# A change to a kernel

A Trainium2 kernel in raw Bass. Each change is traced through the code before it is run; then its result is given, and at the end why.

## The inputs

From the reference program:

~~~python
kernel_name = 'mk_gnn_preln_d2_gnn_r32_1f9c1e'
~~~

The reference program's inputs, by name, type and shape:

~~~text
x: float32 [3125, 64]
src: int32 [53125]
dst: int32 [53125]
edge_attr_16: float32 [53125, 16]
L0_gnn_Wk: float32 [4, 16, 16]
L0_gnn_Wq: float32 [4, 16, 16]
L0_gnn_Wv: float32 [4, 16, 16]
L0_gnn_wk1_w: float32 [16, 16]
L0_gnn_wk1_b: float32 [16]
L0_gnn_wk2_w: float32 [16, 16]
L0_gnn_wk2_b: float32 [16]
L0_gnn_wkl_w: float32 [16, 16]
L0_gnn_wkl_b: float32 [16]
L0_gnn_wv1_w: float32 [16, 16]
L0_gnn_wv1_b: float32 [16]
L0_gnn_wv2_w: float32 [16, 16]
L0_gnn_wv2_b: float32 [16]
L0_gnn_wvl_w: float32 [16, 16]
L0_gnn_wvl_b: float32 [16]
L0_gnn_cen_w: float32 [64, 64]
L0_gnn_cen_b: float32 [64]
L0_gnn_out_w: float32 [64, 64]
L0_gnn_out_b: float32 [64]
L0_gnn_ln_g: float32 [64]
L0_gnn_ln_b: float32 [64]
L1_gnn_fc_w: float32 [512, 64]
L1_gnn_attn_l: float32 [8, 64]
L1_gnn_attn_r: float32 [8, 64]
L1_gnn_gat_bias: float32 [512]
L1_gnn_bn1_gamma: float32 [512]
L1_gnn_bn1_beta: float32 [512]
L1_gnn_w1: float32 [1024, 512]
L1_gnn_b1: float32 [1024]
L1_gnn_w2: float32 [64, 1024]
L1_gnn_b2: float32 [64]
L1_gnn_bn2_gamma: float32 [64]
L1_gnn_bn2_beta: float32 [64]
~~~

## The kernel

This version passes the check below. Parts that the changes do not touch are left out, as marked.

~~~python
from contextlib import ExitStack
import numpy as np
import concourse.bass as bass
from concourse import mybir
F32 = mybir.dt.float32
BF16 = mybir.dt.bfloat16
BF16 = mybir.dt.bfloat16
I32 = mybir.dt.int32
ALU = mybir.AluOpType
ACT = mybir.ActivationFunctionType
AXX = mybir.AxisListType.X
PE = mybir.EngineType.PE
DVE = mybir.EngineType.DVE
P = 128
B = 64
G = 4
# ... lines 17 to 19 left out
class Link:
    def __init__(self, eng, sem):
        self.eng, self.sem, self.base, self.n = eng, sem, 0, 0
# ... lines 23 to 26 left out
    def loop(self, start, it, per):
        self.base, self.n = it * per + start, 0
def upto(it, par, k=1):
    return it * (2 * k) + k * (par + 1)
# ... lines 31 to 34 left out
def blocks_of(nc, engine, blk, it, NB, groups=2):
# ... lines 36 to 40 left out
def banks(nc, st, name, shape):
    size = int(np.prod(shape[1:]))
# ... lines 43 to 48 left out
def masks(nc, E, sb, s_mask):
    E.ones = sb("ones", [P, P], F32)
    E.ident = sb("ident", [P, P], F32)
    E.identb = sb("identb", [P, P], BF16)
    E.notafter = sb("notafter", [P, P], BF16)
    E.after = sb("after", [P, P], F32)
    E.iota_i = sb("iota_i", [P, E.NT], I32)
    E.iota = sb("iota", [P, E.NT], F32)
def masks_pool(nc, pool, E, s_ones, s_mask):
    nc.gpsimd.memset(E.ones[:, :], 1.0).then_inc(s_ones, 1)
    pool.wait_ge(s_ones, 1)
    for out, cmp, way in ((E.ident, ALU.is_equal, 1), (E.after, ALU.is_gt, -1)):
        nc.gpsimd.affine_select(out=out[:, :], in_=E.ones[:, :], pattern=[[-way, P]], compare_op=cmp, fill=0.0,
                                base=0, channel_multiplier=way)
    nc.gpsimd.iota(E.iota_i[:, :], pattern=[[1, E.NT]], base=0, channel_multiplier=0).then_inc(s_mask, 1)
class Rank:
    def __init__(self, nc, sb, ps, sem, n):
        self.oh = sb(n + "_oh", [P, 2, 2, G, B], BF16)
        self.ohT = sb(n + "_ohT", [B, 2, G, P], BF16)
        self.Hb = sb(n + "_Hb", [B, 2, G, B], BF16)
        self.T = sb(n + "_T", [B, 2, 2, B], BF16)
        self.M = sb(n + "_M", [P, G, P], BF16)
        self.zero = sb(n + "_zero", [1, G * B], BF16)
        self.tmp = sb(n + "_tmp", [P, G, B], F32)
        self.posf = sb(n + "_posf", [P, G], F32)
        self.posi = sb(n + "_posi", [P, 3, G], I32)
        self.row = sb(n + "_row", [P, 2, G], I32)
        self.psH = ps(n + "_psH", [B, G, B], F32)
        self.psT = ps(n + "_psT", [B, B], F32)
        self.psHT = ps(n + "_psHT", [B, G, P], F32)
        self.psE = ps(n + "_psE", [P, G, P], F32)
        self.psL = ps(n + "_psL", [P, G, B], F32)
        self.oh_ready = sem(n + "_oh_ready")
        self.hist_ready = sem(n + "_hist_ready")
        self.T_ready = sem(n + "_T_ready")
        self.hT_ready = sem(n + "_hT_ready")
        self.ohT_ready = sem(n + "_ohT_ready")
# ... lines 86 to 92 stand in the diff
def onehot(nc, E, out, part, tile0, n=B):
    return nc.vector.tensor_tensor(out, bc(E.iota[:, None, 0:n], [P, G, n]),
                                   bc(part[:, bass.ds(tile0, G)][:, :, None], [P, G, n]), ALU.is_equal)
def rank_onehots_hi(nc, E, R, keys, tile0, par):
    onehot(nc, E, R.oh[:, par, 0], keys[0], tile0)
def rank_zero(nc, R, link):
    link(nc.vector.memset(R.zero[:, :], 0.0))
def rank_onehots_lo(nc, E, R, keys, tile0, par):
    onehot(nc, E, R.oh[:, par, 1], keys[1], tile0).then_inc(R.oh_ready, 1)
def rank_tensor_hist(nc, pe, E, R, par):
    I = E.identb[0:B, 0:B]
    pe.sem_inc(R.taken, 1)
    for k in (0, 1):
        nc.tensor.matmul(R.psT[:, :], I, R.T[:, par, k], start=(k == 0), stop=False)
    for j in range(G):
        nc.tensor.matmul(R.psH[:, j, :], R.oh[:, par, 0, j, :], R.oh[:, par, 1, j, :], start=True, stop=True)
        last = nc.tensor.matmul(R.psT[:, :], R.oh[:, par, 0, j, :], R.oh[:, par, 1, j, :], start=False, stop=(j == G - 1))
    last.then_inc(R.hist_ready, 1)
    for j in range(G):
        last = nc.tensor.matmul(R.psHT[:, j, :], R.oh[:, par, 0, j, :], E.identb[:, :], start=True, stop=True)
    last.then_inc(R.hT_ready, 1)
def rank_tensor_same(nc, pe, E, R, it, par):
    g1 = upto(it, par)
    pe.wait_ge(R.ohT_ready, g1)
    pe.wait_ge(R.M_ready, g1)
    for j in range(G):
        nc.tensor.matmul(R.psE[:, j, :], R.ohT[:, par, j, :], R.ohT[:, par, j, :], start=True, stop=False)
        last = nc.tensor.matmul(R.psE[:, j, :], E.identb[:, :], E.notafter[:, :], start=False, stop=True)
    last.then_inc(R.same_ready, 1)
def rank_tensor_next(nc, pe, E, R, it, par):
    g1 = upto(it, par)
    pe.wait_ge(R.oh_ready, g1 + 1)
    pe.wait_ge(R.T_ready, g1 + 1)
    rank_tensor_hist(nc, pe, E, R, 1 - par)
def rank_tensor_look(nc, pe, R, it, par):
    pe.wait_ge(R.look_free, upto(it, par))
# ... lines 129 to 138 stand in the diff
        last = nc.tensor.matmul(R.psL[:, j, :], R.M[:, j, :], R.oh[:, par, 1, j, :], start=False,
                                stop=(j == G - 1))
    last.then_inc(R.look_ready, 1)
def rank_scalar(nc, act, R, par, g1):
    act.wait_ge(R.hist_ready, g1)
    act.wait_ge(R.look_ready, g1)
    nc.scalar.activation(R.Hb[:, par], R.psH[:, :, :], ACT.Copy)
    act.wait_ge(R.hT_ready, g1)
    nc.scalar.activation(R.ohT[:, par], R.psHT[:, :, :], ACT.Copy).then_inc(R.ohT_ready, 1)
def rank_scalar_same(nc, act, R, it, par):
    g1 = upto(it, par)
    act.wait_ge(R.same_ready, g1)
    act.wait_ge(R.look_ready, g1 + 1)
    nc.scalar.activation(R.M[:, :, :], R.psE[:, :, :], ACT.Relu).then_inc(R.M_ready, 1)
def rank_positions(nc, link, R, par, pos):
    link(nc.vector.tensor_copy(R.T[:, par, 0], pos))
# ... lines 155 to 161 stand in the diff
    g1 = upto(it, par)
    dve.wait_ge(R.look_ready, g1 + 2)
    nc.vector.tensor_tensor(R.tmp[:, :, :], R.psL[:, :, :], R.oh[:, par, 1], ALU.mult).then_inc(R.look_free, 1)
    dve.wait_ge(R.look_free, g1 + 1)
    rank_onehots_lo(nc, E, R, keys, it * (2 * G) + (par + 2) * G, par)
    link(nc.vector.tensor_reduce(R.posf[:, :], R.tmp[:, :, :], AXX, ALU.add))
    if padoff is not None:
        link(nc.vector.tensor_tensor(R.posi[:, 0], R.posf[:, :], padoff[:, tiles(it, par)], ALU.add))
    else:
        link(nc.vector.tensor_copy(R.posi[:, 0], R.posf[:, :]))
    link(nc.vector.tensor_scalar(R.posi[:, 1], R.posi[:, 0], 127, None, ALU.bitwise_and))
    link(nc.vector.tensor_scalar(R.posi[:, 2], R.posi[:, 0], 7, None, ALU.arith_shift_right))
    dve.wait_ge(scattered[par], 64 * it + 64)
    nc.vector.scalar_tensor_tensor(R.row[:, par], R.posi[:, 1], float(NT), R.posi[:, 2],
                                   ALU.mult, ALU.add).then_inc(R.row_ready, 1)
def twice(nc, out, oh, E):
    return nc.tensor.matmul(out, oh.rearrange("p k c -> p (k c)"), E.identb[:, :], start=True, stop=True)
def onehot_twice(nc, E, out, part):
    return nc.vector.tensor_tensor(out, bc(E.iota[:, None, None, 0:B], [P, G, 2, B]),
                                   bc(part[:, :, None, None], [P, G, 2, B]), ALU.is_equal)
def look_up(nc, out, ohT, A, C, b):
    nc.tensor.matmul(out, ohT, A[:, bass.ds(b, 1), :], start=True, stop=False)
    return nc.tensor.matmul(out, ohT[0:B], C[:, bass.ds(b, 1), :], start=False, stop=True)
def split_keys(nc, link, keyf, keyi, hi, lo, ti):
    link(nc.vector.tensor_copy(keyf, keyi))
    link(nc.vector.tensor_scalar(ti, keyi, 6, None, ALU.arith_shift_right))
    link(nc.vector.tensor_copy(hi, ti))
    link(nc.vector.tensor_scalar(ti, keyi, B - 1, None, ALU.bitwise_and))
    link(nc.vector.tensor_copy(lo, ti))
def histogram_vector(nc, dve, E, H, hi, lo):
    def group(it, par):
        dve.wait_ge(H.counted, upto(it, par))
        for k, part in enumerate((hi, lo)):
            last = nc.vector.tensor_tensor(H.oh[:, par, k], bc(E.iota[:, None, 0:B], [P, G, B]),
                                           bc(part[:, tiles(it, par)][:, :, None], [P, G, B]), ALU.is_equal)
        last.then_inc(H.oh_ready, 1)
    with dve.Fori(0, H.n // (2 * G)) as it:
        for par in (0, 1):
            group(it, par)
def histogram_tensor(nc, pe, E, H):
    nc.tensor.matmul(H.ps[:, :], H.zero[:, 0:B], H.zero[:, 0:B], start=True, stop=False)
    with pe.Fori(0, H.n // (2 * G)) as it:
        for par in (0, 1):
            pe.wait_ge(H.oh_ready, upto(it, par))
# ... lines 206 to 227 left out
def base_vector(nc, dve, E, H, link, T0, blk):
    dve.wait_ge(H.done, 1)
    link(nc.vector.tensor_copy(H.c[:, 0], H.ps[:, :]))
    link(nc.vector.tensor_tensor_scan(H.c[:, 1], E.ones[0:B, 0:B], H.c[:, 0], 0.0, ALU.mult, ALU.add))
# ... lines 232 to 237 left out
    link(nc.vector.tensor_scalar(H.nt[:, 3:4], H.psb[:, 0:1], float(P), None, ALU.mult))
# ... lines 239 to 248 left out
NC = 7
# ... lines 250 to 254 left out
def layernorm(nc, dve, act, link, x, s, sq, s_var, s_sd, n):
# ... lines 256 to 259 left out
    link(nc.vector.tensor_scalar(mean, mean, 1.0 / D, None, ALU.mult))
    link(nc.vector.tensor_tensor(x, x, bc(mean[:, :, None], sh), ALU.subtract))
    link(nc.vector.tensor_tensor(sq, x, x, ALU.mult))
    link(nc.vector.tensor_reduce(r, sq, AXX, ALU.add))
    nc.vector.tensor_scalar(r, r, 1.0 / D, 1e-5, ALU.mult, ALU.add).then_inc(s_var, 1)
    dve.wait_ge(s_sd, n)
    link(nc.vector.reciprocal(r, r))
    link(nc.vector.tensor_tensor(x, x, bc(r[:, :, None], sh), ALU.mult))
def phase_nodes0(nc, E, a, sem):
    N, NB = E.N, E.NB
    CW = NC * B
    with ExitStack() as st:
        def tmp(name, shape, dt):
            return st.enter_context(nc.sbuf_tensor(name, shape, dt))
# ... lines 274 to 292 left out
        psQ = pst("n0_psQ", [P, NC, 68], F32)
        s_in, s_x, s_zero, s_link, s_var, s_sd, s_w, s_wc, s_M, s_q = (
            sem("n0_" + n) for n in ("in", "x", "zero", "link", "var", "sd", "w", "wc", "M", "q"))
        s_h, s_hs, s_T, s_Tc, s_tab, s_t1, s_rest, s_t2, s_third = (
            sem("n0_" + n) for n in ("h", "hs", "T", "Tc", "tab", "t1", "rest", "t2", "third"))
        s_taken = sem("n0_taken")
        H, D = 4, 16
        with nc.Block() as block:
# ... lines 301 to 314 left out
            def _(dve):
# ... lines 316 to 327 left out
                nc.vector.tensor_scalar(WQ[:, :], psQ[0:B, 0, :], 0.25, None, ALU.mult).then_inc(s_M, 1)
# ... lines 329 to 333 left out
                dve.wait_ge(s_T, 1)
                transposed()
                with dve.Fori(0, NB // NC) as c:
# ... lines 337 to 340 left out
                    nc.vector.tensor_tensor(rest[:, :, 2 * B:], psQ[:, :, :], t1[:, :, 2 * B:],
                                            ALU.subtract).then_inc(s_rest, 1)
                    dve.wait_ge(s_T, c + 2)
# ... lines 344 to 350 left out
            def _(act):
# ... lines 352 to 355 left out
                with act.Fori(0, NB // NC) as c:
# ... lines 357 to 363 left out
                    nc.scalar.activation(t1[:, :, 2 * B:], psQ[:, :, :], ACT.Copy).then_inc(s_t1, 1)
# ... lines 365 to 374 left out
            def _(pe):
# ... lines 376 to 381 left out
                nc.tensor.matmul(psQ[0:B, 0, :], bd[:, 2], M[:, :], start=True, stop=True).then_inc(s_q, 1)
                pe.wait_ge(s_M, 1)
                def transpose():
# ... lines 385 to 387 left out
                    last.then_inc(s_T, 1)
                pe.wait_ge(s_hs, 1)
                transpose()
                with pe.Fori(0, NB // NC) as c:
# ... lines 392 to 394 left out
                    for j in range(NC):
                        lhs = hT2[:, j].rearrange("p k c -> p (k c)")
                        nc.tensor.matmul(psKV[:, j, :], lhs, WKV[:, :], start=True, stop=True)
                        last = nc.tensor.matmul(psQ[:, j, :], lhs, WQ[:, :], start=True, stop=True)
# ... lines 399 to 401 left out
def phase_sort_src(nc, E, sem):
    NT, EF = E.NT, E.EF
    with ExitStack() as st:
        def tmp(name, shape, dt):
            return st.enter_context(nc.sbuf_tensor(name, shape, dt))
# ... lines 407 to 414 left out
        with ExitStack() as st2:
# ... lines 416 to 418 left out
            with nc.Block() as block:
# ... lines 420 to 424 left out
                def _(dve):
# ... lines 426 to 434 left out
                    link(nc.vector.tensor_scalar(pad[:, :], E.keyD[:, :], 0.0, 8388608.0, ALU.is_lt, ALU.mult))
# ... lines 436 to 439 left out
        R = Rank(nc, tmp, pst, sem, "RS")
# ... lines 441 to 445 left out
        s_DT, s_ohDT, s_kv, s_pay, s_link, s_taken, s_taken2 = (
            sem("es_" + k) for k in ("DT", "ohDT", "kv", "pay", "link", "taken", "taken2"))
        keys = (hiS, loS)
        def dst_transposed(par):
            for j in range(G):
                last = twice(nc, psDT[:, j], ohD[:, par, j], E)
            last.then_inc(s_DT, 1)
        with nc.Block() as block:
            @block.tensor
            def _(pe):
# ... lines 456 to 460 left out
                with pe.Fori(0, n) as it:
                    blocks = blocks_of(nc, PE, E.blkD, it, E.NB)
                    for par in (0, 1):
                        g1 = upto(it, par)
                        rank_tensor_same(nc, pe, E, R, it, par)
                        rank_tensor_look(nc, pe, R, it, par)
                        rank_tensor_next(nc, pe, E, R, it, par)
                        pe.wait_ge(s_ohDT, g1)
                        dst_transposed(1 - par)
                        pe.wait_ge(s_pay, g1)
                        pe.sem_inc(s_taken, 1)
                        for j in range(G):
                            b = blocks[par * G + j]
                            last = look_up(nc, psKV[:, j], ohDT[:, par, j], E.kvA, E.kvC, b)
                        last.then_inc(s_kv, 1)
                        rank_tensor_look_tile(nc, pe, R, it, par)
            @block.scalar
            def _(act):
                def group(par, g1):
                    rank_scalar(nc, act, R, par, g1)
                    act.wait_ge(s_DT, g1)
                    nc.scalar.activation(ohDT[:, par], psDT[:, :, :], ACT.Copy).then_inc(s_ohDT, 1)
                act.sem_inc(R.M_ready, 1)
                group(0, 1)
                with act.Fori(0, n) as it:
                    for par in (0, 1):
                        rank_scalar_same(nc, act, R, it, par)
                        group(1 - par, upto(it, par) + 1)
            @block.vector
            def _(dve):
                link = Link(dve, s_link)
                dve.sem_inc(R.look_free, 1)
                dve.sem_inc(s_pay, 1)
                def onehots(tile0, par):
                    onehot_twice(nc, E, ohD[:, par], E.loD[:, bass.ds(tile0, G)])
                    rank_onehots_hi(nc, E, R, keys, tile0, par)
                rank_zero(nc, R, link)
                onehots(0, 0)
                rank_onehots_lo(nc, E, R, keys, 0, 0)
                rank_positions(nc, link, R, 0, E.T0S[:, :])
                onehots(G, 1)
                rank_onehots_lo(nc, E, R, keys, G, 1)
                dve.wait_ge(R.hist_ready, 1)
                rank_positions(nc, link, R, 1, R.psT[:, :])
                with dve.Fori(0, n) as it:
# ... lines 506 to 513 stand in the diff
                        nc.vector.tensor_copy(pay[:, par, :, 2 * B:], KL[:, :, tiles(it, par)].rearrange("p k t -> p t k"))
                        dve.wait_ge(s_kv, g1)
                        for k in (0, 1):
                            w = sd[:, tiles(it, par), 2 + k * EF:2 + (k + 1) * EF]
                            last = nc.vector.tensor_tensor(
                                pay[:, par, :, k * B:(k + 1) * B].rearrange("p t (h j) -> p t h j", h=4),
                                psKV[:, :, k * B:(k + 1) * B].rearrange("p t (h j) -> p t h j", h=4),
                                bc(w[:, :, None, :], [P, G, 4, EF]), ALU.mult)
                        last.then_inc(s_pay, 1)
                        rank_rows(nc, dve, E, R, keys, link, it, par, NT, E.scatS, pad)
                    assert link.n == 2 * RANK_LINKS, link.n
            @block.gpsimd
            def _(pool):
                limit = pool.to_reg(P * NT - 1)
                with pool.Fori(0, n) as it:
                    for par in (0, 1):
                        pool.wait_ge(R.row_ready, upto(it, par))
                        pool.wait_ge(s_pay, upto(it, par) + 1)
                        pool.sem_inc(s_taken2, 1)
                        for j in range(G):
                            nc.gpsimd.indirect_dma_start(
                                out=E.ss_rows, out_offset=bass.IndirectOffsetOnAxis(ap=R.row[:, par, j:j + 1], axis=0),
                                in_=pay[:, par, j, :], in_offset=None,
                                bounds_check=limit, oob_is_err=False).then_inc(E.scatS[par], 16)
                for par in (0, 1):
                    pool.wait_ge(E.scatS[par], 64 * n + 64)
U = 4
FAR = 1.0e30
def phase_logits0(nc, E, sem):
    NT, RS, H = E.NT, E.RS, 4
    with ExitStack() as st:
        def tmp(name, shape, dt):
            return st.enter_context(nc.sbuf_tensor(name, shape, dt))
        def pst(name, shape):
            return banks(nc, st, name, shape)
# ... lines 549 to 556 stand in the diff
        s_used, s_keys, s_oh, s_T, s_ohT, s_q, s_link, s_taken = (
            sem("l0_" + k) for k in ("used", "keys", "oh", "T", "ohT", "q", "link", "taken"))
        n = NT // (U * G)
        assert NT % (U * G) == 0
        ss = E.ss.rearrange("p (t f) -> p t f", f=RS)
        def group(it, u):
            return bass.ds(it * (U * G) + u * G, G)
        with nc.Block() as block:
            @block.sync
            def _(sp):
                with sp.Fori(0, n) as it:
                    for u in range(U):
                        sp.wait_ge(s_used, it * U + u + 1)
                        sp.wait_ge(s_keys, it * U + u + 1)
                        sp.dma_start(rows[:, u], ss[:, group(it, u), :]).then_inc(s_in[u], 16)
                sp.wait_ge(s_used, U * (n - 1) + 1 + U)
                sp.wait_ge(s_keys, U * (n - 1) + 1 + U)
                sp.dma_start(rows[:, 0], ss[:, 0:G, :]).then_inc(s_in[0], 16)
                sp.wait_ge(s_used, U * (n - 1) + 2 + U)
                sp.wait_ge(s_keys, U * (n - 1) + 2 + U)
                sp.dma_start(rows[:, 1], ss[:, G:2 * G, :]).then_inc(s_in[1], 16)
                for u in range(U):
                    sp.wait_ge(s_in[u], 16 * n + 16 * (u < 2))
            @block.tensor
            def _(pe):
                def transposed(par):
                    for j in range(G):
                        last = twice(nc, psT[:, j], oh[:, par, j], E)
                    last.then_inc(s_T, 1)
                pe.sem_inc(s_q, 2)
                pe.wait_ge(s_oh, 1)
                transposed(0)
                with pe.Fori(0, n) as it:
                    blocks = blocks_of(nc, PE, E.blkS, it, E.NB, U)
                    for u in range(U):
                        par, g1 = u % 2, it * U + u + 1
                        pe.wait_ge(s_oh, g1 + 1)
                        pe.wait_ge(s_ohT, g1)
                        transposed(1 - par)
                        pe.wait_ge(s_used, g1 + U - 2)
                        pe.sem_inc(s_taken, 1)
                        for j in range(G):
                            b = blocks[u * G + j]
                            last = look_up(nc, psQ[par][:, j], ohT[:, par, j], E.qA, E.qC, b)
                        last.then_inc(s_q, 1)
            @block.scalar
            def _(act):
                act.sem_inc(s_keys, U)
                with act.Fori(0, n) as it:
                    for u in range(U):
                        par, g1 = u % 2, it * U + u + 1
                        act.wait_ge(s_T, g1)
                        act.wait_ge(s_q, g1)
                        nc.scalar.activation(ohT[:, par], psT[:, :, :], ACT.Copy).then_inc(s_ohT, 1)
                        act.wait_ge(s_in[u], 16 * it + 16)
                        nc.scalar.activation(E.keyS[:, group(it, u)], rows[:, u, :, 2 * B], ACT.Copy)
                        nc.scalar.activation(E.loS[:, group(it, u)], rows[:, u, :, 2 * B + 1], ACT.Copy).then_inc(s_keys, 1)
            @block.vector
            def _(dve):
                link = Link(dve, s_link)
                def onehots(u, par):
                    onehot_twice(nc, E, oh[:, par], rows[:, u, :, 2 * B + 1]).then_inc(s_oh, 1)
                dve.sem_inc(s_used, U)
                nc.vector.memset(E.loS[:, NT:], -1.0)
                link(nc.vector.memset(E.lg0[:, NT:], 0.0))
                for u in (0, 1):
# ... lines 623 to 641 stand in the diff
    with ExitStack() as st:
        def tmp(name, shape, dt=F32):
            return st.enter_context(nc.sbuf_tensor(n + name, shape, dt))
        def pst(name, shape):
            return banks(nc, st, n + name, shape)
        X = tmp("X", [Q, 4, H, P])
        up = tmp("up", [Q, 4, H, P])
        down = tmp("down", [Q, 4, H, P])
        K = tmp("K", [Q, 4, P])
        Rup = tmp("Rup", [Q, 4, P])
        Rdown = tmp("Rdown", [Q, 4, P])
        e1 = tmp("e1", [Q, 4, H])
        e2 = tmp("e2", [Q, 4, H])
        ends = tmp("ends", [H, 4, NT])
        same = tmp("same", [H, 4, NT])
        run = tmp("run", [H, 2, NT])
        carry = tmp("carry", [H, 2, NT])
        cq = tmp("cq", [Q, 2, 4, H])
        psX = [pst("psX0", [Q, P * 4]), pst("psX1", [Q, P * 4])]
        psE = [pst(f"psE{k}", [H, NT]) for k in range(4)]
        psMt = [pst("psMt0", [P, 4 * Q]), pst("psMt1", [P, 4 * Q])]
        psC = psMt[1][0:Q, 0:2 * 4 * H]
        s_X, s_Xc, s_link, s_ends, s_E, s_carry, s_C, s_M, s_Mt, s_sub, s_exp = (
            sem(n + k) for k in ("X", "Xc", "link", "ends", "E", "carry", "C", "M", "Mt", "sub", "exp"))
        HX = -(-H // 4)
        steps = [(c, k) for c in range(4) for k in range(HX + 1)]
        with nc.Block() as block:
            @block.tensor
            def _(pe):
                for i, (c, k) in enumerate(steps):
                    if i >= 2:
                        pe.wait_ge(s_Xc, i - 1)
                    if k < HX:
                        for h in range(4):
                            last = nc.tensor.matmul(psX[i % 2][:, h * P:(h + 1) * P], lg[:, c * Q:(c + 1) * Q, 4 * k + h],
                                                    E.ident[:, :], start=True, stop=True)
                    else:
# ... lines 679 to 703 left out
            def _(dve):
# ... lines 705 to 717 left out
                link(nc.vector.tensor_scalar(Rup[:, :, 1:P], Rup[:, :, 1:P], FAR, -FAR, ALU.mult, ALU.add))
# ... lines 719 to 734 left out
                link(nc.vector.tensor_tensor(same[:, 2, 1:NT], same[:, 0, 1:NT], same[:, 1, 1:NT], ALU.mult))
                link(nc.vector.tensor_tensor(same[:, 3, 0:NT - 1], same[:, 0, 1:NT], same[:, 1, 0:NT - 1], ALU.mult))
                link(nc.vector.tensor_scalar(same[:, 0], same[:, 0], FAR, -FAR, ALU.mult, ALU.add))
                link(nc.vector.tensor_scalar(same[:, 2, 1:NT], same[:, 2, 1:NT], FAR, -FAR, ALU.mult, ALU.add))
                link(nc.vector.tensor_scalar(same[:, 3, 0:NT - 1], same[:, 3, 0:NT - 1], FAR, -FAR, ALU.mult, ALU.add))
# ... lines 740 to 748 left out
                link(nc.vector.tensor_scalar(Rup[:, :, :], Rup[:, :, :], FAR, -FAR, ALU.mult, ALU.add))
                link(nc.vector.tensor_scalar(Rdown[:, :, :], Rdown[:, :, :], FAR, -FAR, ALU.mult, ALU.add))
# ... lines 751 to 768 left out
def phase_sum0(nc, E, sem):
    NT, RS, H = E.NT, E.RS, 4
    V = B + H
    with ExitStack() as st:
        def tmp(name, shape, dt):
            return st.enter_context(nc.sbuf_tensor(name, shape, dt))
        rows = tmp("a0_rows", [P, U, G, RS], F32)
# ... lines 776 to 782 left out
        with nc.Block() as block:
            @block.sync
            def _(sp):
                with sp.Fori(0, n) as it:
                    for u in range(U):
                        sp.wait_ge(s_val, it * U + u + 1)
                        sp.dma_start(rows[:, u], ss[:, bass.ds(it * (U * G) + u * G, G), :]).then_inc(s_in[u], 16)
                sp.wait_ge(s_val, U * (n - 1) + 1 + U)
                sp.dma_start(rows[:, 0], ss[:, 0:G, :]).then_inc(s_in[0], 16)
                sp.wait_ge(s_val, U * (n - 1) + 2 + U)
                sp.dma_start(rows[:, 1], ss[:, G:2 * G, :]).then_inc(s_in[1], 16)
# ... lines 794 to 806 left out
            def _(dve):
# ... lines 808 to 810 left out
                def values(tile0, u, par, loaded):
# ... lines 812 to 814 left out
                    nc.vector.tensor_copy(val[:, par, :, B:], E.lg0[:, sl, :])
                    yield
                    dve.wait_ge(s_in[u], loaded)
                    nc.vector.tensor_tensor(val[:, par, :, 0:B].rearrange("p t (h j) -> p t h j", h=H),
                                            rows[:, u, :, B:2 * B].rearrange("p t (h j) -> p t h j", h=H),
                                            bc(E.lg0[:, sl, :][:, :, :, None], [P, G, H, B // H]),
                                            ALU.mult).then_inc(s_val, 1)
# ... lines 822 to 825 left out
                with dve.Fori(0, n) as it:
                    blocks = blocks_of(nc, DVE, E.blkS, it, E.NB, U)
                    link.loop(0, it, U * (G - 1))
# ... lines 829 to 844 left out
                    assert link.n == U * (G - 1)
# ... lines 846 to 849 left out
def phase_nodes1(nc, E, a, sem):
    N, NB = E.N, E.NB
    CW = NC * B
    H = 4
    H1 = 8
    with ExitStack() as st:
        def tmp(name, shape, dt=F32):
            return st.enter_context(nc.sbuf_tensor("n1_" + name, shape, dt))
# ... lines 858 to 865 left out
        rows = tmp("rows", [1, 2, B])
# ... lines 867 to 884 left out
        psL = pst("psL", [B, 2 * H1])
        psE = pst("psE", [B, NC, 2 * H1])
        names = ("zero", "in", "link", "S", "G", "O", "z", "act", "soft", "ssp", "Y", "y", "var", "sd", "h", "at", "atc",
                 "L", "w", "hs", "T", "Tc", "E", "Ec", "b", "bc", "out", "taken", "x")
        (s_zero, s_in, s_link, s_S, s_G, s_O, s_z, s_act, s_soft, s_ssp, s_Y, s_y, s_var, s_sd, s_h, s_at, s_atc,
         s_L, s_w, s_hs, s_T, s_Tc, s_E, s_Ec, s_b, s_bc, s_out, s_taken, s_x) = (sem("n1_" + k) for k in names)
# ... lines 891 to 893 left out
        with nc.Block() as block:
            @block.sync
            def _(sp):
# ... lines 897 to 900 left out
                sp.dma_start(rows[:, 0], row(a["L0_gnn_out_b"])).then_inc(s_in, 16)
# ... lines 902 to 923 left out
            def _(pe):
# ... lines 925 to 932 left out
                for k in (0, 1):
                    for h in range(H1):
                        last = nc.tensor.matmul(psL[:, k * H1 + h:k * H1 + h + 1], fcw[:, h], attnT[:, k, h:h + 1],
# ... lines 936 to 955 left out
                with pe.Fori(0, n) as c:
# ... lines 957 to 959 left out
                    for j in range(NC):
                        nc.tensor.matmul(psY[:, j], ssp[:, j * B:(j + 1) * B], outw[:, :], start=True, stop=False)
                        last = nc.tensor.matmul(psY[:, j], E.ones[0:1, 0:B], rows[:, 1], start=False, stop=True)
                    last.then_inc(s_Y, 1)
                with pe.Fori(0, n) as c:
# ... lines 965 to 968 left out
                    last.then_inc(s_T, 1)
# ... lines 970 to 976 left out
            def _(act):
# ... lines 978 to 993 left out
                with act.Fori(0, n) as c:
                    nc.scalar.activation(hs[:, :, :], h1[:, bass.ds(c * NC, NC), 0:B], ACT.Copy).then_inc(s_hs, 1)
                    act.wait_ge(s_T, c + 1)
            @block.vector
            def _(dve):
# ... lines 999 to 1004 left out
                nc.vector.tensor_copy(WLR[:, :], psL[:, :]).then_inc(s_w, 1)
                dve.wait_ge(s_b, 1)
                nc.vector.scalar_tensor_tensor(rows[:, 1], psY[0:1, 0, :], -float(np.log(2.0)), rows[:, 0],
                                               ALU.mult, ALU.add).then_inc(s_bc, 1)
                dve.sem_inc(s_z, 1)
                def normal(c):
# ... lines 1011 to 1016 left out
                    nc.vector.tensor_tensor(E.acc0[0:B, ds], E.acc0[0:B, ds], r[:, :], ALU.mult).then_inc(s_G, 1)
                    link(nc.vector.scalar_tensor_tensor(z[:, ds], Sb[:, :], cols[:, 0:1], r[:, :], ALU.mult, ALU.mult))
# ... lines 1019 to 1023 left out
                with dve.Fori(0, n - 1) as c:
                    link.loop(3, c, 3)
                    normal(c + 1)
                    add(c)
                link.loop(3, n - 1, 3)
# ... lines 1029 to 1039 left out
                link(nc.vector.tensor_tensor(y, y, bc(lnrow[:, 0][:, None, :], [B, NB, B]), ALU.mult))
# ... lines 1041 to 1046 left out
                with dve.Fori(0, n) as c:
                    dve.wait_ge(s_T, c + 1)
# ... lines 1049 to 1054 left out
def phase_gather1(nc, E, sem):
    NT, H, W = E.NT, 8, B + 8
    with ExitStack() as st:
        def tmp(name, shape, dt=F32):
            return st.enter_context(nc.sbuf_tensor("g1_" + name, shape, dt))
# ... lines 1060 to 1062 left out
        ohT = tmp("ohT", [B, 2, G, P])
# ... lines 1064 to 1068 left out
        s_oh, s_T, s_ohT, s_r, s_lg, s_link, s_free, s_taken, s_taken2 = (
            sem("g1_" + k) for k in ("oh", "T", "ohT", "r", "lg", "link", "free", "taken", "taken2"))
        n = NT // (2 * G)
        hd = E.hg.rearrange("p (t f) -> p t f", f=W)
        with nc.Block() as block:
            @block.gpsimd
            def _(pool):
                with pool.Fori(0, n) as it:
                    for par in (0, 1):
                        pool.wait_ge(s_oh, upto(it, par))
                        pool.wait_ge(s_free, upto(it, par))
                        pool.wait_ge(s_lg, upto(it, par))
# ... lines 1081 to 1100 left out
            def _(pe):
                with pe.Fori(0, n) as it:
                    blocks = blocks_of(nc, PE, E.blkD, it, E.NB)
                    for par in (0, 1):
                        g1 = upto(it, par)
# ... lines 1106 to 1109 left out
                        last.then_inc(s_T, 1)
# ... lines 1111 to 1113 left out
                        for j in range(G):
                            b = blocks[par * G + j]
                            last = nc.tensor.matmul(psR[:, j], ohT[:, par, j], E.ertab[:, bass.ds(b, 1), :],
# ... lines 1117 to 1119 left out
            def _(act):
                act.sem_inc(s_ohT, 1)
                with act.Fori(0, n) as it:
                    for par in (0, 1):
                        act.wait_ge(s_T, upto(it, par))
                        nc.scalar.activation(ohT[:, par], psT[:, :, :], ACT.Copy).then_inc(s_ohT, 1)
            @block.vector
            def _(dve):
# ... lines 1128 to 1136 left out
                with dve.Fori(0, n) as it:
                    link.loop(0, it, 2)
                    for par in (0, 1):
# ... lines 1140 to 1144 left out
                        dve.wait_ge(s_r, upto(it, par))
                        dve.wait_ge(s_g[par], it * 64 + 64)
                        link(nc.vector.tensor_tensor(sum_[:, :, :], g[:, par, :, B:], psR[:, :, :], ALU.add))
                        nc.vector.scalar_tensor_tensor(E.lg1[:, tiles(it, par), :], sum_[:, :, :], 0.2, sum_[:, :, :],
                                                       ALU.mult, ALU.max).then_inc(s_lg, 1)
                    assert link.n == 2
def phase_sum1(nc, E, sem):
    NT, H, W = E.NT, 8, B + 8
    with ExitStack() as st:
        def tmp(name, shape, dt=F32):
            return st.enter_context(nc.sbuf_tensor("a1_" + name, shape, dt))
        rows = tmp("rows", [P, 2, G, W])
# ... lines 1157 to 1166 left out
        def product(par, j):
            return (val[:, par, j, 0:4].rearrange("p k (h c) -> p (k h) c", h=2), bc(rows[:, par, j, None, 0:B], [P, H, B]),
                    bc(val[:, par, j, 4, 0:H][:, :, None], [P, H, B]))
        with nc.Block() as block:
            @block.sync
            def _(sp):
                with sp.Fori(0, n) as it:
                    for par in (0, 1):
                        sp.wait_ge(s_val, upto(it, par))
                        sp.wait_ge(s_valA, upto(it, par))
                        sp.wait_ge(s_valP, upto(it, par))
                        sp.dma_start(rows[:, par], hd[:, tiles(it, par), :]).then_inc(s_in[par], 16)
                for s in (s_val, s_valA, s_valP):
                    sp.wait_ge(s, 2 * n + 1)
                sp.dma_start(rows[:, 0], hd[:, 0:G, :]).then_inc(s_in[0], 16)
# ... lines 1182 to 1184 left out
            def _(pe):
# ... lines 1186 to 1189 left out
                with pe.Fori(0, n) as it:
                    for par in (0, 1):
                        g1 = upto(it, par)
# ... lines 1193 to 1202 left out
            def _(act):
                def values(par, ez, loaded):
                    act.wait_ge(s_ez, ez)
                    act.wait_ge(s_in[par], loaded)
                    for j in of_act:
                        for h in range(H):
                            last = nc.scalar.activation(val[:, par, j, h // 2, (h % 2) * B:(h % 2 + 1) * B],
                                                        rows[:, par, j, 0:B], ACT.Copy,
# ... lines 1211 to 1213 left out
                with act.Fori(0, n) as it:
                    for par in (0, 1):
                        values(par, upto(it, par), 16 * it + 16)
                values(0, 2 * n + 1, 16 * n + 16)
            @block.gpsimd
            def _(pool):
                def values(par, ez, loaded):
                    pool.wait_ge(s_ez, ez)
                    pool.wait_ge(s_in[par], loaded)
                    for j in of_pool:
                        out, h, e = product(par, j)
                        last = nc.gpsimd.tensor_tensor(out, h, e, ALU.mult)
                    last.then_inc(s_valP, 1)
                pool.sem_inc(s_valP, 2)
                with pool.Fori(0, n) as it:
                    for par in (0, 1):
                        values(par, upto(it, par), 16 * it + 16)
                values(0, 2 * n + 1, 16 * n + 16)
            @block.vector
            def _(dve):
# ... lines 1234 to 1236 left out
                def values(tile0, par, free, loaded):
# ... lines 1238 to 1245 left out
                    for j in of_dve:
                        out, h, e = product(par, j)
                        last = nc.vector.tensor_tensor(out, h, e, ALU.mult)
                    last.then_inc(s_val, 1)
                def add(it, par, blocks):
                    dve.wait_ge(s_sum, upto(it, par) + 1)
# ... lines 1252 to 1260 left out
                    dve.wait_ge(s_acc, upto(it, par) + 2)
                dve.sem_inc(s_sum, 1)
                values(0, 0, None, 16)
                with dve.Fori(0, n) as it:
                    blocks = blocks_of(nc, DVE, E.blkD, it, E.NB)
                    link.loop(0, it, 2 * (G - 1))
                    for par in (0, 1):
                        values(it * (2 * G) + (par + 1) * G, 1 - par, upto(it, par), 16 * it + 16 * (par + 1))
                        add(it, par, blocks)
                    assert link.n == 2 * (G - 1)
def phase_dense1(nc, E, a, out, sem):
# ... lines 1272 to 1275 left out
    with ExitStack() as st:
        def tmp(name, shape, dt=F32):
            return st.enter_context(nc.sbuf_tensor("d_" + name, shape, dt))
# ... lines 1279 to 1316 left out
        with nc.Block() as block:
# ... lines 1318 to 1451 left out
            def _(dve):
# ... lines 1453 to 1458 left out
                def normalized(c, chunk, width):
                    for k in range(4):
# ... lines 1461 to 1463 left out
                        link(nc.vector.tensor_tensor(v, ps[k % 2][:, :], rb[:, k % 2], ALU.mult))
# ... lines 1465 to 1468 left out
                with dve.Fori(0, n - 1) as c:
                    link.loop(2, c, 4)
                    normalized(c, bass.ds(c, 1), CW)
                link.loop(2, n - 1, 4)
# ... lines 1473 to 1497 left out
def batchnorm_scale(nc, dve, link, mean, var, sd, scale, shift, gamma, beta, s_sd, s_sdd, n):
# ... lines 1499 to 1501 left out
    link(nc.vector.tensor_tensor(scale, sd, gamma, ALU.mult))
    link(nc.vector.tensor_tensor(shift, mean, scale, ALU.mult))
# ... lines 1504 to 1507 left out
        def tmp(name, shape, dt):
            return st.enter_context(nc.sbuf_tensor(name, shape, dt))
        def pst(name, shape, dt):
            return banks(nc, st, name, shape)
        H = Hist(nc, tmp, pst, sem, "D", NT0)
# ... lines 1513 to 1522 left out
        last = E.E - full * NT0
# ... lines 1524 to 1586 left out
def phase_nets(nc, E, sem):
# ... lines 1588 to 1590 left out
    with ExitStack() as st:
        def tmp(name, shape):
            return st.enter_context(nc.sbuf_tensor("e_" + name, shape, F32))
        U = tmp("U", [P, NT0 // G * P])
# ... lines 1595 to 1600 left out
        s_at, s_T, s_Tc, s_N, s_Nc, s_abs, s_exp, s_ln, s_ssp, s_W, s_Wc, s_b, s_link, s_taken = (
            sem("e_" + k) for k in ("at", "T", "Tc", "N", "Nc", "abs", "exp", "ln", "ssp", "W", "Wc", "b", "link", "taken"))
        n = NT0 // (NG * G)
        half = n // 4 * 2
        assert NT0 % (NG * G) == 0 and n % 2 == 0
        cuts = (slice(0, half * CW), slice(half * CW, n * CW))
        def two(it, par, k=0):
# ... lines 1608 to 1610 left out
        with nc.Block() as block:
            @block.tensor
            def _(pe):
                nc.tensor.matmul(psW[0][:, 0:P], E.ones[:, :], E.W2[:, :], start=True, stop=True).then_inc(s_b, 1)
                pe.sem_inc(s_N, 2)
                def transposed(par):
# ... lines 1617 to 1620 left out
                    last.then_inc(s_T, 1)
# ... lines 1622 to 1645 left out
            def _(act):
# ... lines 1647 to 1649 left out
                act.sem_inc(s_T, 2)
                attrs(0, 0)
                attrs(NG * G, 1)
                with act.Fori(0, n // 2) as it:
                    for par in (0, 1):
                        c1 = two(it, par)
                        act.wait_ge(s_T, c1 + 2)
# ... lines 1657 to 1668 left out
            def _(dve):
# ... lines 1670 to 1673 left out
                link(nc.vector.scalar_tensor_tensor(E.b2[:, :], psW[0][:, 0:P], -float(np.log(2.0)), E.b2[:, :],
                                                    ALU.mult, ALU.add))
                dve.sem_inc(s_Wc, 2)
                with dve.Fori(0, n // 2) as it:
                    for par in (0, 1):
                        dve.wait_ge(s_T, two(it, par) + 2)
# ... lines 1680 to 1698 left out
def phase_sort_dst(nc, E, sem):
    NT, NT0 = E.NT, E.NT0
    W = 2 * E.EF
    with ExitStack() as st:
        def tmp(name, shape, dt):
            return st.enter_context(nc.sbuf_tensor(name, shape, dt))
        def pst(name, shape, dt):
            return banks(nc, st, name, shape)
        R = Rank(nc, tmp, pst, sem, "RD")
        pay = tmp("payD", [P, 2, G, E.RD], F32)
        s_link, s_pay, s_taken = sem("s_linkD"), sem("s_payD"), sem("s_takenD")
        n = NT0 // (2 * G)
        keys = (E.hi0, E.lo0)
        with nc.Block() as block:
            @block.tensor
            def _(pe):
                pe.sem_inc(R.look_ready, 2)
                pe.wait_ge(R.oh_ready, 1)
                pe.wait_ge(R.T_ready, 1)
                rank_tensor_hist(nc, pe, E, R, 0)
                with pe.Fori(0, n) as it:
                    for par in (0, 1):
                        rank_tensor_same(nc, pe, E, R, it, par)
                        rank_tensor_look(nc, pe, R, it, par)
                        rank_tensor_next(nc, pe, E, R, it, par)
                        rank_tensor_look_tile(nc, pe, R, it, par)
            @block.scalar
            def _(act):
                act.sem_inc(R.M_ready, 1)
                rank_scalar(nc, act, R, 0, 1)
                with act.Fori(0, n) as it:
                    for par in (0, 1):
                        rank_scalar_same(nc, act, R, it, par)
                        rank_scalar(nc, act, R, 1 - par, upto(it, par) + 1)
                        act.wait_ge(E.scatD[par], 64 * it + 64)
                        nc.scalar.activation(pay[:, par, :, 0:2],
                                             E.key0[:, :, tiles(it, par)].rearrange("p k t -> p t k"), ACT.Copy)
                        nc.scalar.activation(pay[:, par, :, 2:E.RD].rearrange("p t c -> p t c"),
                                             E.X[:, bass.ds(it * (2 * G * W) + par * G * W, G * W)].rearrange(
                                                 "p (t c) -> p t c", c=W), ACT.Copy).then_inc(s_pay, 1)
            @block.vector
            def _(dve):
                link = Link(dve, s_link)
                dve.sem_inc(R.look_free, 1)
                rank_zero(nc, R, link)
                for par in (0, 1):
                    rank_onehots_hi(nc, E, R, keys, par * G, par)
                    rank_onehots_lo(nc, E, R, keys, par * G, par)
                    if par == 0:
                        rank_positions(nc, link, R, 0, E.T0D[:, :])
                dve.wait_ge(R.hist_ready, 1)
                rank_positions(nc, link, R, 1, R.psT[:, :])
# ... lines 1751 to 1757 stand in the diff
                    assert link.n == 2 * RANK_LINKS, link.n
            @block.gpsimd
            def _(pool):
                with pool.Fori(0, n) as it:
                    for par in (0, 1):
                        pool.wait_ge(R.row_ready, upto(it, par))
                        pool.wait_ge(s_pay, upto(it, par))
                        pool.sem_inc(s_taken, 1)
                        for j in range(G):
                            nc.gpsimd.indirect_dma_start(
                                out=E.sd_rows, out_offset=bass.IndirectOffsetOnAxis(ap=R.row[:, par, j:j + 1], axis=0),
                                in_=pay[:, par, j, :], in_offset=None).then_inc(E.scatD[par], 16)
                for par in (0, 1):
                    pool.wait_ge(E.scatD[par], 64 * n + 64)
def build(nc, a, out, dbg=None):
    E = Env()
    E.N, E.E, E.EF = a["x"].shape[0], a["src"].shape[0], a["edge_attr_16"].shape[1]
    E.NB = -(-E.N // B)
    per = 2 * G * P
    E.NT0 = -(-E.E // per) * 2 * G
    most = (E.NT0 * P + E.NB * (P - 1)) // P
    E.NT = -(-most // (4 * G)) * 4 * G
    E.RD = 2 + 2 * E.EF
    E.RS = 2 * B + 2
    sdt = nc.dram_tensor("by_dst", (P, E.NT * E.RD), F32, kind="Internal").ap()
    E.sd = sdt
    sst = nc.dram_tensor("by_src", (P, E.NT * E.RS), F32, kind="Internal").ap()
    E.ss = sst
    E.ss_rows = sst.rearrange("p (t f) -> (p t) f", f=E.RS)
    E.table1 = nc.dram_tensor("table1", (E.NB * B, B + 8), F32, kind="Internal").ap()
    E.hg = nc.dram_tensor("by_dst_h", (P, E.NT * (B + 8)), F32, kind="Internal").ap()
    E.sd_rows = sdt.rearrange("p (t f) -> (p t) f", f=E.RD)
    with ExitStack() as top:
        def sb(name, shape, dt):
            return top.enter_context(nc.sbuf_tensor(name, shape, dt))
        taken = []
        def sem(name):
            taken.append(nc.alloc_semaphore(name))
            return taken[-1]
        masks(nc, E, sb, None)
        E.T0D = sb("T0D", [B, B], F32)
        E.blkD = sb("blkD", [1, E.NT], I32)
        E.T0S = sb("T0S", [B, B], F32)
        E.blkS = sb("blkS", [1, E.NT], I32)
        E.loD = sb("loD", [P, E.NT + 2 * G], F32)
        E.keyD = sb("keyD", [P, E.NT], F32)
        E.srcI = sb("srcI", [P, E.NT + G], I32)
        E.x1 = sb("x1", [B, E.NB, B], F32)
        E.ertab = sb("ertab", [B, E.NB, 8], F32)
        E.scatD = [sem("scatD0"), sem("scatD1")]
        E.scatS = [sem("scatS0"), sem("scatS1")]
# ... lines 1809 to 1830 left out
        with ExitStack() as first:
# ... lines 1832 to 1843 left out
            with ExitStack() as st:
                sb2 = stack(st)
                E.lg0 = sb2("lg0", [P, E.NT + 2 * G, 4], F32)
# ... lines 1847 to 1849 left out
                phase_softmax(nc, E, sem, "m0_", E.lg0, E.keyS, 4, E.acc0[:, :])
# ... lines 1851 to 1879 left out
~~~

## The check

Each version is built for the chip and then run in the instruction-level simulator with its race detector on. The run must end, and the outputs must be finite and agree with the reference within bounds. A version can fail by a data race, a semaphore race, a deadlock, NaN or inf, wrong values, a read of memory that it has not written, or a refusal by the build. The simulator fills memory that was never written with NaN and refuses most reads of bytes that still belong to an earlier tile.

## Change 1, to the kernel above

~~~diff
--- before.py
+++ after.py
@@ -86,7 +86,6 @@
         self.same_ready = sem(n + "_same_ready")
         self.M_ready = sem(n + "_M_ready")
         self.look_ready = sem(n + "_look_ready")
-        self.before_ready = sem(n + "_before_ready")
         self.look_free = sem(n + "_look_free")
         self.row_ready = sem(n + "_row_ready")
         self.taken = sem(n + "_taken")
@@ -129,10 +128,9 @@
     nc.tensor.matmul(R.psL[:, :, :], R.zero[0:1, 0:P], R.zero[0:1, :], start=True, stop=False)
     for j in range(G):
         nc.tensor.matmul(R.psL[:, j, :], R.ohT[:, par, j, :], R.T[:, par, 0, :], start=False, stop=False)
-        last = nc.tensor.matmul(R.psL[:, j, :], R.ohT[:, par, j, :], R.T[:, par, 1, :], start=False, stop=False)
+        nc.tensor.matmul(R.psL[:, j, :], R.ohT[:, par, j, :], R.T[:, par, 1, :], start=False, stop=False)
         for i in range(j):
-            last = nc.tensor.matmul(R.psL[:, j, :], R.ohT[:, par, j, :], R.Hb[:, par, i, :], start=False, stop=False)
-    last.then_inc(R.before_ready, 1)
+            nc.tensor.matmul(R.psL[:, j, :], R.ohT[:, par, j, :], R.Hb[:, par, i, :], start=False, stop=False)
 def rank_tensor_look_tile(nc, pe, R, it, par):
     pe.wait_ge(R.M_ready, upto(it, par) + 1)
     for j in range(G):
@@ -155,7 +153,6 @@
     nc.vector.tensor_tensor(R.T[:, par, 1], pos, R.T[:, par, 0], ALU.subtract).then_inc(R.T_ready, 1)
 def rank_vector_next(nc, dve, R, link, it, par):
     dve.wait_ge(R.hist_ready, upto(it, par) + 1)
-    dve.wait_ge(R.before_ready, upto(it, par))
     rank_positions(nc, link, R, par, R.psT[:, :])
 RANK_LINKS = 1 + 4
 def rank_rows(nc, dve, E, R, keys, link, it, par, NT, scattered, padoff=None):
@@ -506,8 +503,6 @@
                     link.loop(3, it, 2 * RANK_LINKS)
                     for par in (0, 1):
                         g1 = upto(it, par)
-                        dve.wait_ge(R.hT_ready, g1)
-                        dve.wait_ge(s_DT, g1)
                         onehots(it * (2 * G) + (par + 2) * G, par)
                         rank_vector_next(nc, dve, R, link, it, par)
                         dve.wait_ge(E.scatS[par], 64 * it + 64)
@@ -549,8 +544,8 @@
         rows = tmp("l0_rows", [P, U, G, RS], F32)
         oh = tmp("l0_oh", [P, 2, G, 2, B], BF16)
         ohT = tmp("l0_ohT", [P, 2, G, P], BF16)
-        prod = tmp("l0_prod", [P, G, B], F32)
-        dot = tmp("l0_dot", [P, G, H], F32)
+        prod = tmp("l0_prod", [P, 2, G, B], F32)
+        dot = tmp("l0_dot", [P, 2, G, H], F32)
         psT = pst("l0_psT", [P, G, P])
         psQ = [pst(f"l0_psQ{k}", [P, G, B + H]) for k in (0, 1)]
         s_in = [sem(f"l0_in{u}") for u in range(U)]
@@ -623,19 +618,18 @@
                     dve.wait_ge(s_in[u], 16)
                     onehots(u, u)
                 with dve.Fori(0, n) as it:
-                    link.loop(1, it, 3 * U)
+                    link.loop(1, it, 2 * U)
                     for u in range(U):
                         par, g1 = u % 2, it * U + u + 1
-                        dve.wait_ge(s_T, g1)
                         dve.wait_ge(s_in[(u + 2) % U], 16 * it + 16 * (1 + (u + 2) // U))
                         onehots((u + 2) % U, par)
                         dve.wait_ge(s_q, g1 + 2)
-                        link(nc.vector.tensor_tensor(prod[:, :, :], rows[:, u, :, 0:B], psQ[par][:, :, 0:B], ALU.mult))
-                        link(nc.vector.tensor_reduce(dot[:, :, :], prod[:, :, :].rearrange("p t (h j) -> p t h j", h=H),
+                        link(nc.vector.tensor_tensor(prod[:, par], rows[:, u, :, 0:B], psQ[par][:, :, 0:B], ALU.mult))
+                        link(nc.vector.tensor_reduce(dot[:, par], prod[:, par].rearrange("p t (h j) -> p t h j", h=H),
                                                      AXX, ALU.add))
-                        link(nc.vector.tensor_tensor(E.lg0[:, group(it, u), :], dot[:, :, :], psQ[par][:, :, B:], ALU.add))
-                        dve.sem_inc(s_used, 1)
-                    assert link.n == 3 * U, link.n
+                        nc.vector.tensor_tensor(E.lg0[:, group(it, u), :], dot[:, par], psQ[par][:, :, B:],
+                                                ALU.add).then_inc(s_used, 1)
+                    assert link.n == 2 * U, link.n
 def phase_softmax(nc, E, sem, n, lg, key, H, sums):
     NT = E.NT
     Q = NT // 4
@@ -1751,7 +1745,6 @@
                 with dve.Fori(0, n) as it:
                     link.loop(3, it, 2 * RANK_LINKS)
                     for par in (0, 1):
-                        dve.wait_ge(R.hT_ready, upto(it, par))
                         rank_onehots_hi(nc, E, R, keys, it * (2 * G) + (par + 2) * G, par)
                         rank_vector_next(nc, dve, R, link, it, par)
                         rank_rows(nc, dve, E, R, keys, link, it, par, NT, E.scatD)
~~~

### Trace

Step 1. Hunks in order.
- `Rank.__init__`: semaphore `before_ready` goes.
- `rank_tensor_look`: the increment after the `R.T` and `R.Hb` matmuls into `psL` goes; the matmuls stay.
- `rank_vector_next`: the wait on `before_ready` goes; `R.T[:, par]` is rewritten after it.
- `phase_sort_src`, vector: waits on `R.hT_ready` and `s_DT` go, ahead of `onehots`, which writes `ohD[:, par]` and `R.oh[:, par, 0]`.
- `phase_logits0`: `prod` and `dot` get a parity dimension.
- `phase_logits0`, vector loop: the `s_T` wait goes, links drop from 3 to 2 per group, and `s_used` moves onto the last add.
- `phase_sort_dst`, vector: the `hT_ready` wait goes, ahead of `rank_onehots_hi`.

Step 2. `before_ready`. It covered the write of `R.T[:, par]` for group g1+2 against the PE reads of it in `rank_tensor_look` for group g1. Does the remaining `dve.wait_ge(R.hist_ready, upto(it, par) + 1)` cover this? The PE order within a trip is `rank_tensor_same`, `rank_tensor_look`, `rank_tensor_next`. The last of these runs `rank_tensor_hist` for group g1+1 and its `last.then_inc(R.hist_ready, 1)` brings the count to g1+1. The Trainium skill, on TensorE, states that matmuls start and complete in program order, so the look matmuls of group g1 are finished when the count arrives. At it=0, par=0 the wait is for 2, which is the hist of group 2, issued after look of group 1. At par=1 it is 3, after look of group 2. The histogram reads of `R.T[:, par]` for group g1 are earlier still. No printed line still uses the removed name. This removal is sound.

Step 3. `hT_ready` in `phase_sort_dst`, middle trips. `rank_onehots_hi` writes `R.oh[:, par, 0]` for group g1+2. The last PE reader of the old contents is `nc.tensor.matmul(R.psHT[:, j, :], R.oh[:, par, 0, j, :], ...)` of group g1, issued after the `hist_ready` increment. The preceding `rank_rows`, for group g1-1, waits `dve.wait_ge(R.look_ready, g1 + 2)` with its own g1, hence count g1+1 here. `pe.sem_inc(R.look_ready, 2)` starts the count at 2, so g1+1 means that group g1-1 has finished its look tile. PE issues that after `rank_tensor_next` of group g1-1, which contains the `psHT` matmuls of group g1. For g1 = 2 and upward the old wait is therefore implied, at it=5 as on the last trip.

Step 4. The same place on the first trip, it=0, par=0, g1=1. There is no preceding `rank_rows`. What has the Vector engine waited for?
- Its own links.
- `dve.wait_ge(R.hist_ready, 1)` ahead of the loop.

Then `rank_positions(nc, link, R, 1, R.psT[:, :])` runs, its printed ends touching `R.T[:, 1]` and `psT`, and the loop's first instruction writes `R.oh[:, 0, 0]`. On PE, `rank_tensor_hist(nc, pe, E, R, 0)` increments `hist_ready` on the last `psT` matmul, and only after that issues four matmuls reading `R.oh[:, 0, 0, j, :]` into `psHT`, ending with `hT_ready`. The count `hist_ready` = 1 says nothing about those four.

Could another edge close it? `T_ready` and `oh_ready` go from Vector to PE, the wrong way. `look_ready` is first awaited by Vector in `rank_rows`, which follows this write. `rank_scalar` waits on `hT_ready`, but Vector awaits nothing from ScalarE before the write. The link semaphore belongs to Vector alone. So the write for group 3 and the PE reads for group 1 are unordered, in the same SBUF bytes. The removed `dve.wait_ge(R.hT_ready, upto(it, par))`, with value 1, was the only printed edge. Time spent in `rank_positions` makes an actual overlap unlikely but gives no order.

Step 5. `phase_sort_src`. The loop start has the same shape: `dve.wait_ge(R.hist_ready, 1)`, `rank_positions` for parity 1, then `onehots(8, 0)`, which writes `ohD[:, 0]` and `R.oh[:, 0, 0]`. Lines 456 to 460, the PE prologue, are left out, so where it calls `dst_transposed(0)` and the first histogram is unseen. The histogram function is printed, however, and its `psHT` reads follow the `hist_ready` increment wherever it is called. The hole of step 4 therefore recurs for `R.oh`. For `ohD` on later trips, `dst_transposed(1 - par)` of trip g1-1 precedes `rank_tensor_look_tile` of that trip, so `look_ready` covers it as in step 3. For the first trip the unseen prologue decides.

Step 6. `phase_logits0`, the `s_T` wait. `onehots((u + 2) % U, par)` rewrites `oh[:, par]`, which PE reads in `transposed(par)` for group g1. For g1 of 2 or more, Vector's previous group waited `s_q` for g1+1. With `pe.sem_inc(s_q, 2)`, that means the look-up of group g1-1 is complete, and PE issued `transposed` for group g1 before it. Covered.

For g1 = 1, PE runs `pe.wait_ge(s_oh, 1)` then `transposed(0)`. Vector runs `onehots(0, 0)`, `onehots(1, 1)`, then in the loop waits `s_in[2]` for 16 and writes `oh[:, 0]`. That load needs `s_used` and `s_keys` at 3, both met by the initial increments of 4. No edge comes from PE. This is a second unordered pair, printed in full.

Step 7. The rest of `phase_logits0`. With `link(nc.vector.memset(E.lg0...))` the base is 1, and two links for each of four groups gives 8 per trip, matching the assertion. Is `dot[:, par]` overwritten while the unlinked add of group g1-2 reads it? Vector waits `s_q` for g1+2, and PE reached that only after `pe.wait_ge(s_used, g1 + U - 2)`, which, starting from 4, needs the add of group g1-2 complete. The same chain guards `psQ[par]`. `prod[:, par]` is read by the linked reduce. The load of `rows[:, u]` waits for the same counted add, and the linked product precedes it. The final count is 4n+4, and SP needs 4n+2. Growth is 1024 + 64 bytes per partition, which is small. Operands stay in SBUF with one PSUM input per instruction.

Step 8. Weighing. No deadlock arises: only waits are removed, and the moved increment keeps its counts. Values would probably come out right under typical timing. The faults found in the printed lines are the first-trip write-after-read pairs: `R.oh[:, 0, 0]` against the `psHT` matmuls in `phase_sort_dst`, likewise in `phase_sort_src`, and `oh[:, 0]` against `transposed(0)` in `phase_logits0`. The sort by destination probably runs first, since `E.sd` feeds `phase_sort_src`. The forecast is that the race detector reports the unordered access to the one-hot buffer there. A pass remains possible if loop entry carries some order that the printed lines do not show, or if only overlap in time is reported.

Verdict before the run: it fails with a data race (chance of passing: 27 in 100).

### Result

The version failed with a data race.

~~~text
RaceCondition: Single-core race (core 0)
WRITE(RD_oh) without proper synchronization with prior op READ(RD_oh) which is PE instruction #1090, but this WRITE is only synchronized with PE instructions through #1089.
Prior Instruction I-646 :  PE Matmult out=[dt.float32@RD_psHT_set:[[512, 64], [1, 128]]] in=[dt.bfloat16@identb_set:[[128, 128], [1, 128]], dt.bfloat16@RD_oh_set:[[1024, 128], [1, 64]]] start_tensor_calc=True stop_tensor_calc=True tile_size=(128, 64) tile_position=(0, 0) 
Current Instruction I-855 : DVE TensorTensor out=[dt.bfloat16@RD_oh_set:[[1024, 128], [1, 256]]] in=[dt.float32@iota_set:[[464, 128], [0, 4], [1, 64]], dt.float32@hi0_set:R[DVE_tmp_862][[424, 128], [1, 4], [0, 64]]] op=AluOpType.is_equal 
~~~

## Trying a fix

Step 4 found this fault. `I-646`, PE #1090, is the first `psHT` read of `RD_oh`; `I-855` is the DVE one-hot write from `hi0`. Synchronization through #1089 reaches only the `hist_ready` matmul. Steps 5 and 6 name the sibling holes, so each loop needs an entry wait.

~~~diff
--- before.py
+++ after.py
@@ -500,4 +500,6 @@
                 dve.wait_ge(R.hist_ready, 1)
                 rank_positions(nc, link, R, 1, R.psT[:, :])
+                dve.wait_ge(R.hT_ready, 1)
+                dve.wait_ge(s_DT, 1)
                 with dve.Fori(0, n) as it:
                     link.loop(3, it, 2 * RANK_LINKS)
@@ -618,4 +620,5 @@
                     dve.wait_ge(s_in[u], 16)
                     onehots(u, u)
+                dve.wait_ge(s_T, 1)
                 with dve.Fori(0, n) as it:
                     link.loop(1, it, 2 * U)
@@ -1743,4 +1746,5 @@
                 dve.wait_ge(R.hist_ready, 1)
                 rank_positions(nc, link, R, 1, R.psT[:, :])
+                dve.wait_ge(R.hT_ready, 1)
                 with dve.Fori(0, n) as it:
                     link.loop(3, it, 2 * RANK_LINKS)
~~~

Each entry wait restores the first value of a removed wait, at the same point in Vector's order, so it adds no deadlock. From group 2 on, `look_ready` and `s_q` cover the one-hot reads. The remaining risks are the last `lg0` adds, which now carry `s_used` without a link and rest on the block's end, the larger `prod` and `dot`, and a detector that does not follow order through PE. These look small. Chance of passing: 87 in 100.

The patched version passed the check.

The run confirms that the reported pair is ordered and that the check finds no second fault; the patched version was not run on a chip. The patch cures the fault and keeps the per-trip waits out of all three loops. No run tested the hunks for `phase_sort_src` and `phase_logits0` alone, so neither is proven. In both sorts the wait on `hT_ready` could also stand before `rank_positions`. Whether the wait on `s_DT` could do so rests on the left-out PE prologue.

## Why change 1 failed

The rule, from the Trainium skill's overview: engines are unsynchronized, so an awaited increment orders only the work it follows. In the passing kernel `dve.wait_ge(R.hT_ready, upto(it, par))`, with value 1, protected the first one-hot write in the loop; the writes from group 2 on had `look_ready` besides. A chip has no ordering here either, so harm is possible; how often the accesses would overlap there was not measured.

The trace in hindsight. Step 4 decided it.

One false phrase, in step 8: "only waits are removed". The `last.then_inc(R.before_ready, 1)` increment went as well; no printed wait on it remains, so the no-deadlock reasoning stands.

The counts in steps 3, 6 and 7 recount correctly. Step 5 left `ohD` to the left-out PE prologue, which stays unseen; the patched version restores the first `s_DT` wait there. Step 8 guessed that the destination sort probably runs first; the report names its buffer, which supports that.

The patched version also closes the holes of steps 5 and 6, through entry waits on `hT_ready` and `s_T`; no message reported them separately.

To carry over. When a loop's wait is dropped because the previous trip's waits imply it, check the first trip separately: some wait, explicit drain or barrier that remains ahead of an engine's first write must cover every earlier read of the bytes that it overwrites, including reads by matmuls issued after the one that carries the awaited increment.
